# A change to a kernel

A Trainium2 kernel in raw Bass. Each change is traced through the code before it is run; then its result is given, and at the end why.

## The inputs

The reference program's inputs, by name, type and shape:

~~~text
L0_attn_a_hidden_states: float32 [4, 256, 512]
L0_attn_a_w_attn: float32 [512, 1536]
L0_attn_a_b_attn: float32 [1536]
L0_attn_a_w_proj: float32 [512, 512]
L0_attn_a_b_proj: float32 [512]
L0_attn_b_w_gate: float32 [1376, 512]
L0_attn_b_w_up: float32 [1376, 512]
L0_attn_b_w_down: float32 [512, 1376]
L0_ffn_gate_w: float32 [513, 3]
L0_ffn_gate_b: float32 [3]
L0_ffn_w1: float32 [3, 512, 512]
L0_ffn_b1: float32 [3, 512]
L0_ffn_w2: float32 [3, 512, 512]
L0_ffn_b2: float32 [3, 512]
~~~

## The kernel

This version passes the check below. Parts that the changes do not touch are left out, as marked.

~~~python
from contextlib import ExitStack
import numpy as np
import concourse.bass as bass
from concourse import mybir
F32 = mybir.dt.float32
BF16 = mybir.dt.bfloat16
U16 = mybir.dt.uint16
I32 = mybir.dt.int32
ALU = mybir.AluOpType
ACT = mybir.ActivationFunctionType
AX = mybir.AxisListType
P = 128
# ... lines 13 to 23 left out
    def __init__(self, sem, per, credit=0):
        self.sem, self.per, self.credit = sem, per, credit
# ... lines 26 to 30 left out
def need(eng, signal, step, k):
    if isinstance(step, int) and signal.count(step, k) <= 0:
        return
    eng.wait_ge(signal.sem, signal.count(step, k))
# ... lines 35 to 38 left out
def shift(step, n):
    return Step(step.var, step.mul, step.add + n) if isinstance(step, Step) else step + n
# ... lines 41 to 56 left out
class FFNSignals:
    def __init__(self, sig, name, E):
        self.row = sig(name + "_row", 1)
# ... lines 60 to 67 left out
        self.y_add = sig(name + "_y_add", 1, credit=1)
        self.b2_add = sig(name + "_b2_add", E)
class MLPSignals:
    def __init__(self, sig, picks, slow):
        self.turned = sig("mlp_turned", 1)
        self.kept = sig("mlp_kept", 1)
        self.row = sig("mlp_row", 1)
# ... lines 75 to 80 left out
        self.pick = sig("mlp_pick", picks)
        self.check = sig("mlp_check", 1)
# ... lines 83 to 87 left out
        self.y_add = sig("mlp_y_add", 1, credit=1)
# ... lines 89 to 111 left out
def build(nc, x_in, w_attn, b_attn, w_proj, b_proj, w_gate, w_up, w_down,
          gate_w, gate_b, w1_in, b1_in, w2_in, b2_in, k_alibi, q_alibi, out, stop=None):
    B, S, D = x_in.shape
    H = k_alibi.shape[1]
    HD = D // H
    KC = D // P
    T = B * S // P
    TB = S // P
    E = w1_in.shape[0]
    I = w_gate.shape[0]
# ... lines 122 to 124 left out
    HT = D // P
# ... lines 126 to 135 left out
    with ExitStack() as ctx:
        def sem(name):
            return ctx.enter_context(nc.semaphore(name))
        def sig(name, per, credit=0):
            return Signal(sem(name), per, credit)
# ... lines 141 to 162 left out
        NBIAS = 3 * D + D + E * D
        bias3 = sb("bias3", [P, NBIAS], BF16)
        B_ATTN, B_PROJ, B_1 = 0, 3 * D, 4 * D
# ... lines 166 to 179 left out
        ones32 = sb("ones32", [P, P], F32)
# ... lines 181 to 196 left out
        failed = sb("failed", [P, 1], F32)
# ... lines 198 to 202 left out
        wqkv = sb("wqkv", [P, KC, 3 * D], F32)
        qk_tok = sb("qk_tok", [P, TB, 2 * D], F32)
        parts = sb("parts", [P, 2, 3, HT, S], BF16)
        resid = sb("resid", [P, 2, 2 * S], F32)
        gathered_end = at[0]
        wproj = sb("wproj", [P, KC, D], F32)
        actT = sb("actT", [P, KC, S], F32)
# ... lines 210 to 226 left out
        b_raw = sb("b_raw", [P, NBIAS], F32)
# ... lines 228 to 230 left out
        w1_sb = sb("w1_sb", [P, E, KC, D], F32)
        w2_sb = sb("w2_sb", [P, E, KC, D], F32)
# ... lines 233 to 235 left out
        hT = sb("hT", [P, 2, KC, P], F32, h_sb_at)
        funs = sb("funs", [P, 2, 3, D], F32)
        act_tok = sb("act_tok", [P, 2, 2, D], F32)
        aT = sb("aT", [P, 2, KC, P], F32)
# ... lines 240 to 243 left out
        wgT = sb("wgT", [P, KC, I], F32, region[0])
        wuT = sb("wuT", [P, KC, I], F32, region[1])
# ... lines 246 to 248 left out
        down_raw = sb("down_raw", [P, KC, I], F32, arena)
        assert 4 * KC * I <= 4 * E * KC * D
# ... lines 251 to 255 left out
        at_prodT = max(at[0], 0)
        prodT = sb("prodT", [P, IC, P], F32, at_prodT)
        assert at_prodT + 4 * IC * P <= region[0], (at_prodT + 4 * IC * P, region[0])
        ps = ctx.enter_context(nc.psum_tensor("ps", [P, 8, 512], F32))
        x_first, x_rest = sem("x_first"), sem("x_rest")
        wqkv_in, wproj_in, alibi_in, bias_in = sem("wqkv_in"), sem("wproj_in"), sem("alibi_in"), sem("bias_in")
        consts, ident_ok, bits_set = sem("consts"), sem("ident_ok"), sem("bits_set")
        bias_cut, bias_zero, bias_in2 = sem("bias_cut"), sem("bias_zero"), sem("bias_in2")
        Signal.waits = sem("waits")
        stat = sig("stat", 2 * TB)
        rstd_ok = sig("rstd_ok", 2)
# ... lines 267 to 272 left out
        tr_ps = sig("tr_ps", 4)
        part1 = sig("part1", 4)
# ... lines 275 to 281 stand in the diff
        s_ps = sig("s_ps", NG)
        max_ok = sig("max_ok", 2 * NG)
# ... lines 284 to 299 left out
        route1, route2 = RouteSignals(sig, "route1", E), RouteSignals(sig, "route2", E)
        ffn1, ffn2 = FFNSignals(sig, "ffn1", E), FFNSignals(sig, "ffn2", E)
        SLOW = 1 + 4 * BITS + 8
        PICKS = 1 + 3 * (PROBES - 1) + 10
        mlp = MLPSignals(sig, PICKS, SLOW)
        gate_in, w12_in = sem("gate_in"), sem("w12_in")
        mlp_w_in, down_in, w12_in2 = sem("mlp_w_in"), sem("down_in"), sem("w12_in2")
        out_done = sem("out_done")
        cuts = nc.dram_tensor("cuts", (2, 3, D, S), BF16, kind="Internal").ap()
        x_v = x_in.rearrange("b (j p) d -> p (b j) d", p=P)
        out_v = out.rearrange("b (j p) d -> p (b j) d", p=P)
        gate_v = gate_row[:, :].rearrange("p (d e) -> p d e", e=E)
# ... lines 312 to 315 left out
        check_ps = ps[0:1, 7, 0:1]
        up_ps = ps[:, 3:6, :].rearrange("p b n -> p (b n)")[:, 0:I]
        ROW_BANK, CHECK_BANK, PROD_BANK, Y_BANK = 6, 7, (6, 7, 6), 7
        block = ctx.enter_context(nc.Block())
# ... lines 320 to 325 stand in the diff
            sp.dma_start(x_sb[:, TB:T, :], x_v[:, TB:T, :]).then_inc(x_rest, 16)
            sp.dma_start(kst[TROWS:MROWS, :, :].bitcast(U16), k_alibi).then_inc(alibi_in, 16)
            sp.dma_start(qst[TROWS:SROWS, :, :].bitcast(U16), q_alibi).then_inc(alibi_in, 16)
            sp.dma_start(gate_row[:, :], gate_w.rearrange("d e -> (d e)").partition_broadcast(P)).then_inc(gate_in, 16)
            sp.dma_start(gate_bias[:, :], gate_b.partition_broadcast(P)).then_inc(gate_in, 16)
            sp.dma_start(b2_row[:, :, :].rearrange("p e n -> p (e n)"),
# ... lines 332 to 344 stand in the diff
                            sp.dma_start(
                                stack[HD * t:HD * t + HD, hs, :],
                                cuts[side, term[1 - side]].rearrange("(h d) t -> d h t", d=HD)[:, hs, :],
                            ).then_inc(scat[half].sem, 16)
            gather(0, -1)
            with sp.Fori(0, B - 1) as b:
                gather(b + 1, b)
            need(sp, qkv_ps, B - 1, 3 * TB)
            for half in range(2):
                need(sp, scat[half], B - 1, scat[half].per)
            for e in range(E):
                sp.dma_start(w1_sb[:, e], w1_in[e].rearrange("(c p) n -> p c n", p=P)).then_inc(w12_in, 16)
            for e in range(E):
                sp.dma_start(w2_sb[:, e], w2_in[e].rearrange("(c p) n -> p c n", p=P)).then_inc(w12_in, 16)
            need(sp, y_ps, B - 1, TB)
            full = I // P * P
            for raw, w in ((gate_raw, w_gate), (up_raw, w_up)):
                sp.dma_start(raw[:, 0:I // P, :], w[0:full].rearrange("(c p) n -> p c n", p=P)).then_inc(mlp_w_in, 16)
                if full < I:
                    sp.dma_start(raw[0:I - full, I // P, :], w[full:I]).then_inc(mlp_w_in, 16)
            if stop == 0:
                need(sp, x_add, B - 1, TB)
                sp.dma_start(out_v, x_sb[:, :, :]).then_inc(out_done, 16)
                sp.wait_ge(out_done, 16)
                sp.wait_ge(w12_in, 96)
                sp.wait_ge(mlp_w_in, 64)
                return
            if stop == 1:
                need(sp, ffn1.b2_add, T - 1, E)
                sp.dma_start(out_v, x_sb[:, :, :]).then_inc(out_done, 16)
                sp.wait_ge(out_done, 16)
                sp.wait_ge(mlp_w_in, 64)
                return
            need(sp, ffn1.pre, T - 1, 2)
            sp.dma_start(down_raw[:, :, :], w_down.rearrange("(c p) n -> p c n", p=P)).then_inc(down_in, 16)
            need(sp, mlp.turned, 3 * IC - 1, 1)
            for e in range(E):
                sp.dma_start(w1_sb[:, e], w1_in[e].rearrange("(c p) n -> p c n", p=P)).then_inc(w12_in2, 16)
            if stop == 2:
                need(sp, mlp.y_add, T - 1, 1)
                sp.dma_start(out_v, x_sb[:, :, :]).then_inc(out_done, 16)
                sp.wait_ge(out_done, 16)
                sp.wait_ge(w12_in2, 48)
                return
            for n in range(T):
                need(sp, ffn2.b2_add, n, E)
                sp.dma_start(out_v[:, n, :], x_sb[:, n, :]).then_inc(out_done, 16)
            sp.wait_ge(out_done, 16 * T)
        @block.gpsimd
        def _(pool):
# ... lines 395 to 400 left out
            def constants():
# ... lines 402 to 404 left out
                nc.gpsimd.memset(ones32[:, :], 1.0).then_inc(consts, 1)
# ... lines 406 to 419 left out
                nc.gpsimd.tensor_tensor(text[:, :], ones32[:, :], vision[:, :], ALU.subtract).then_inc(consts, 1)
# ... lines 421 to 424 left out
            def ln(b):
                need_apart(pool, stat, b, 2 * TB)
                nc.gpsimd.tensor_scalar(spread[:, :], moments[:, :, 1], EPS, None, ALU.add).then_inc(rstd_ok.sem, 1)
                need(pool, rstd_ok, b, 1)
# ... lines 429 to 435 stand in the diff
                                            parts[:, side, 1, 2 * pair:2 * pair + 2, :], ALU.subtract
                                            ).then_inc(part3.sem, 1)
# ... lines 438 to 467 left out
            def take_row(ffn, n, i, before):
                need(pool, before.rows, n, 1)
                need_apart(pool, ffn.hT_ps, shift(n, -2), 1)
                nc.gpsimd.tensor_copy(h_cur[:, i, :], h_all[:, index(n), :]).then_inc(ffn.row.sem, 1)
# ... lines 472 to 482 left out
            ffn_pool(ffn1, norm2, norm3)
# ... lines 484 to 495 left out
            ffn_pool(ffn2, norm4, None)
        @block.scalar
        def _(act):
            act.sem_inc(route1.mag.sem, 1)
            act.sem_inc(route2.mag.sem, 1)
# ... lines 501 to 509 stand in the diff
                for j in range(TB):
                    need(act, hT_ps, b, j + 1)
                    nc.scalar.copy(actT[:, :, j * P:(j + 1) * P],
                                   work[j].rearrange("p (c t) -> p c t", c=KC)).then_inc(hT_ok.sem, 1)
                for j in range(TB):
                    need(act, qkv_ps, b, 3 * j + 1)
                    nc.scalar.mul(qk_tok[:, j, 0:D], work[j % 2], SCALE).then_inc(qv_out.sem, 1)
                    need(act, qkv_ps, b, 3 * j + 3)
                    nc.scalar.copy(v_stage[:, j, :], work[j % 2]).then_inc(qv_out.sem, 1)
            def maxima(b):
# ... lines 520 to 522 left out
                need(act, nmT_ok, b, 1)
                for m in range(MAX_PARTS):
                    act.dma_start(qst[SROWS + m:SROWS + m + 1, :, :],
# ... lines 526 to 532 stand in the diff
                    if f >= 1:
                        second_part(b, f - 1)
# ... lines 535 to 541 stand in the diff
            def attend(b):
                for g in range(NG):
                    need(act, sT_ps, b, g + 1)
# ... lines 545 to 548 left out
                for j in range(TB):
                    need(act, oT_ps, b, j + 1)
                    nc.scalar.copy(actT[:, :, j * P:(j + 1) * P],
                                   work[j].rearrange("p (c t) -> p c t", c=KC)).then_inc(oT_ok.sem, 1)
            def magnitudes(norm, route, step):
                need(act, norm.rows, step, 1)
                t = index(step)
                need(act, route.mag, shift(step, -1), 1)
                nc.scalar.activation(abs_junk[:, :], h_all[:, t, :], ACT.Abs,
                                     accum_out=abs_sum[:, bass.ds(t, 1)]).then_inc(route.mag.sem, 1)
            project(0)
            cut(0, range(4))
            with act.Fori(0, B - 1) as b:
                project(b + 1)
# ... lines 563 to 567 left out
            for t in range(T - 2 * TB):
                magnitudes(norm2, route1, t)
            attend(B - 1)
            for t in range(T - 2 * TB, T):
                magnitudes(norm2, route1, t)
            if stop == 0:
                return
            def route_act(route):
                need(act, route.shifted, 0, 1)
                nc.scalar.activation(tiny[:, 10, :], tiny[:, 0, :], ACT.Exp).then_inc(route.exp.sem, 1)
            def functions(ffn, n, i, s):
                need(act, ffn.pre, n, s + 1)
                need(act, ffn.mix, shift(n, -1), 4 * (s + 1))
# ... lines 581 to 584 left out
            def ffn_act_step(ffn, n, i, back, front, mid):
                if back:
                    for s in range(2):
                        need(act, ffn.aT_ps, shift(n, -2), s + 1)
                        nc.scalar.copy(aT[:, s, :, :], ps[:, 4 + s, :].rearrange("p (c t) -> p c t", c=KC)
                                       ).then_inc(ffn.aT.sem, 1)
                if front:
                    need(act, ffn.hT_ps, n, 1)
                    nc.scalar.copy(hT[:, i, :, :], ps[:, 7, :].rearrange("p (c t) -> p c t", c=KC)
                                   ).then_inc(ffn.hT.sem, 1)
                if mid:
                    functions(ffn, shift(n, -1), 1 - i, 1)
                if front:
# ... lines 598 to 606 left out
            route_act(route1)
            ffn_act(ffn1)
# ... lines 609 to 612 left out
            for u in range(3 * IC):
                need(act, mlp.turned, u, 1)
                c, n = u % IC, rows_of(u)
                if u < 2 * IC:
                    nc.scalar.copy((wgT, wuT)[u // IC][:, :, c * P:c * P + n],
                                   ps[:, u % 6, :].rearrange("p (c t) -> p c t", c=KC)[:, :, 0:n]
# ... lines 619 to 621 left out
            def gate_act(n, i):
                need(act, mlp.hT_ps, n, 1)
                nc.scalar.copy(hT[:, i, :, :], ps[:, ROW_BANK, :].rearrange("p (c t) -> p c t", c=KC)
                               ).then_inc(mlp.hT.sem, 1)
            def sizes(n):
                need(act, mlp.gate, n, 1)
                need(act, mlp.prod, shift(n, -1), 3)
                need(act, mlp.slow, shift(n, -1), SLOW)
# ... lines 630 to 633 left out
            def mlp_act_step(n, i, back, front):
                if front:
                    gate_act(shift(n, 1), 1 - i)
                if front:
                    sizes(shift(n, 1))
                if back:
                    magnitudes(norm4, route2, shift(n, -1))
# ... lines 641 to 647 left out
            magnitudes(norm4, route2, T - 1)
            if stop == 2:
                return
            route_act(route2)
            ffn_act(ffn2)
        @block.vector
        def _(dve):
            def ln(b, first):
# ... lines 656 to 664 left out
                                            rstd[:, j:j + 1], ALU.subtract, ALU.mult).then_inc(h_ok.sem, 1)
            def keys(b, j):
                need(dve, qkv_ps, b, 3 * j + 2)
# ... lines 668 to 674 stand in the diff
                    r = resid[:, f % 2, :].rearrange("p (h t) -> p h t", h=2)
                    nc.vector.tensor_tensor(r, work[f % 2].rearrange("p (h t) -> p h t", h=2),
                                            parts[:, side, 0, 2 * pair:2 * pair + 2, :],
# ... lines 678 to 699 left out
            def second_norm(b, j, part):
# ... lines 701 to 705 left out
                else:
                    logit_rows(norm2, route1, t)
# ... lines 708 to 743 left out
            def logit_rows(norm, route, step):
                need(dve, norm.rows, step, 1)
                t = index(step)
                for e in range(E):
                    need(dve, route.logit, step, e)
                    nc.vector.scalar_tensor_tensor(out=junk[:, :], in0=h_all[:, t, :], scalar=1.0,
                                                   in1=gate_v[:, 0:D, e], op0=ALU.mult, op1=ALU.mult,
                                                   accum_out=logits[:, t, e:e + 1]).then_inc(route.logit.sem, 1)
            def cut_bias(lo, hi, n):
                r = t = b_raw[0:65, lo:hi]
                nc.vector.tensor_copy(b_p1[0:65, lo:hi], r).then_inc(bias_cut, 1)
                dve.wait_ge(bias_cut, n + 1)
                nc.vector.tensor_tensor(t, r, b_p1[0:65, lo:hi], ALU.subtract).then_inc(bias_cut, 1)
                dve.wait_ge(bias_cut, n + 2)
                nc.vector.tensor_copy(b_p2[0:65, lo:hi], t).then_inc(bias_cut, 1)
                nc.vector.tensor_copy(bias3[0:1, lo:hi], b_p1[0:1, lo:hi]).then_inc(bias_cut, 1)
                dve.wait_ge(bias_cut, n + 3)
                nc.vector.tensor_copy(bias3[32:33, lo:hi], b_p2[32:33, lo:hi]).then_inc(bias_cut, 1)
                nc.vector.tensor_tensor(bias3[64:65, lo:hi], t[64:65], b_p2[64:65, lo:hi],
                                        ALU.subtract).then_inc(bias_cut, 1)
            nc.vector.memset(b_raw[0:65, :], 0.0).then_inc(bias_zero, 1)
            nc.vector.memset(bias3[0:65, :], 0.0).then_inc(bias_zero, 1)
            dve.sem_inc(x_add.sem, TB)
            dve.sem_inc(route1.logit.sem, 1)
            dve.sem_inc(route2.logit.sem, 1)
            dve.wait_ge(x_first, 16)
            ln(0, True)
            dve.wait_ge(bias_in, 48)
            dve.wait_ge(bias_zero, 2)
            cut_bias(B_ATTN, B_ATTN + 3 * D, 0)
# ... lines 774 to 779 left out
            dve.wait_ge(gate_in, 48)
# ... lines 781 to 796 left out
            def route_dve(route):
                done = [0]
                def link(ins):
                    done[0] += 1
                    ins.then_inc(route.chain.sem, 1)
                    dve.wait_ge(route.chain.sem, done[0])
                def row(i, n):
                    return tiny[:, i, 0:n]
                tt, ts = nc.vector.tensor_tensor, nc.vector.tensor_scalar
                need(dve, route.logit, T - 1, E)
                need(dve, route.sums, 0, 1)
                ratio, vis = row(3, B), row(4, B)
                link(ts(vis, ps[:, 6, 0:B], 1.0 / (VISION * D), 1e-8, ALU.mult, ALU.add))
                link(nc.vector.reciprocal(row(5, B), vis))
                link(nc.vector.scalar_tensor_tensor(out=ratio, in0=ps[:, 6, B:2 * B], scalar=1.0 / ((S - VISION) * D),
                                                    in1=row(5, B), op0=ALU.mult, op1=ALU.mult))
                rg = row(6, B * E).rearrange("p (b e) -> p b e", b=B)
# ... lines 814 to 816 left out
                lg = row(7, T * E).rearrange("p (t e) -> p t e", t=T)
                link(tt(lg.rearrange("p (b j) e -> p b j e", b=B), logits[:, :, :].rearrange("p (b j) e -> p b j e", b=B),
                        rg.unsqueeze(2).broadcast_to([P, B, TB, E]), ALU.add))
                link(nc.vector.tensor_reduce(row(8, T), lg, AX.X, ALU.max))
                tt(row(0, T * E).rearrange("p (t e) -> p t e", t=T), lg,
                   row(8, T).unsqueeze(2).broadcast_to([P, T, E]), ALU.subtract).then_inc(route.shifted.sem, 1)
                need(dve, route.exp, 0, 1)
                ex = row(10, T * E).rearrange("p (t e) -> p t e", t=T)
                link(nc.vector.tensor_reduce(row(8, T), ex, AX.X, ALU.add))
                link(nc.vector.reciprocal(row(11, T), row(8, T)))
                p = row(12, T * E).rearrange("p (t e) -> p t e", t=T)
                link(tt(p, ex, row(11, T).unsqueeze(2).broadcast_to([P, T, E]), ALU.mult))
                pf = p.rearrange("p (b j) e -> p b j e", b=B)[:, :, 0, :]
                ab, ac, bc = row(14, B), row(15, B), row(16, B)
# ... lines 831 to 833 left out
                rank = row(17, E * B).rearrange("p (e b) -> p e b", e=E)
# ... lines 835 to 839 left out
                sel = row(19, 2 * E * B)
                for s_ in range(2):
                    link(ts(sel[:, s_ * E * B:(s_ + 1) * E * B], row(17, E * B), float(s_), None, ALU.is_equal))
# ... lines 843 to 845 left out
                nc.vector.tensor_copy(row(20, T * E).bitcast(BF16)[:, 0:2 * E * B], sel).then_inc(route.rank.sem, 1)
                a, b, c = p[:, :, 0], p[:, :, 1], p[:, :, 2]
                top = row(13, 2 * T).rearrange("p (s t) -> p s t", s=2)
                link(tt(row(14, T), a, b, ALU.max))
                link(tt(row(15, T), a, b, ALU.min))
                link(tt(top[:, 0, :], row(14, T), c, ALU.max))
                link(tt(row(16, T), row(14, T), c, ALU.min))
                link(tt(top[:, 1, :], row(15, T), row(16, T), ALU.max))
                link(tt(row(17, T), top[:, 0, :], top[:, 1, :], ALU.add))
                link(ts(row(17, T), row(17, T), 1e-8, None, ALU.add))
                link(nc.vector.reciprocal(row(18, T), row(17, T)))
                link(tt(top, top, row(18, T).unsqueeze(1).broadcast_to([P, 2, T]), ALU.mult))
                need(dve, route.spread, 0, 1)
# ... lines 859 to 865 left out
                ts(coef[:, :, :, 2], coef[:, :, :, 2], 0.5, None, ALU.mult).then_inc(route.coef.sem, 1)
                need(dve, route.coef, 0, 1)
# ... lines 868 to 883 left out
            def finish(ffn, n, after, route):
# ... lines 885 to 887 left out
                nc.vector.tensor_tensor(x, ps[:, 6, :], x, ALU.add).then_inc(ffn.y_add.sem, 1)
                need(dve, ffn.y_add, n, 1)
# ... lines 890 to 895 left out
            def ffn_dve_step(ffn, n, i, after, back, front, mid):
                if mid:
                    mix(ffn, shift(n, -1), 1 - i, 1)
                if back:
                    finish(ffn, shift(n, -2), after, None)
                if front:
                    mix(ffn, n, i, 0)
            def ffn_dve(ffn, after):
                dve.sem_inc(ffn.y_add.sem, 1)
# ... lines 905 to 911 left out
            route_dve(route1)
            ffn_dve(ffn1, norm3)
            if stop == 1:
                return
            def search(n):
                k = [0]
                def link(ins):
                    ins.then_inc(mlp.pick.sem, 1)
                    k[0] += 1
                    need(dve, mlp.pick, n, k[0])
# ... lines 922 to 933 left out
                need_apart(dve, mlp.prodT_ps, shift(n, -1), 3)
                link(nc.vector.scalar_tensor_tensor(out=mlp_prod[:, :], in0=mlp_size[:, :], scalar=guess[:, :],
                                                    in1=mlp_size[:, :], op0=ALU.is_lt, op1=ALU.mult))
                need_apart(dve, mlp.pick, n, k[0])
# ... lines 938 to 940 left out
                need_apart(dve, mlp.pick, n, k[0])
# ... lines 942 to 947 left out
                link(nc.vector.tensor_scalar(failed[:, :], cut_count[:, :], float(KEEP), None, ALU.not_equal))
                assert k[0] == PICKS, (k[0], PICKS)
            def product(n):
# ... lines 951 to 955 left out
                need_apart(dve, mlp.check, n, 1)
                nc.vector.tensor_copy(failures[0:1, :], check_ps).then_inc(mlp.prod.sem, 1)
# ... lines 958 to 963 left out
            def search_bits(n):
# ... lines 965 to 997 left out
                link(nc.vector.scalar_tensor_tensor(out=mlp_flag[:, :], in0=mlp_size[:, :], scalar=cut,
                                                    in1=mlp_flag[:, :], op0=ALU.is_ge, op1=ALU.subtract))
# ... lines 1000 to 1009 stand in the diff
            dve.sem_inc(mlp.y_add.sem, 1)
            dve.wait_ge(bits_set, BITS + 17)
# ... lines 1012 to 1019 stand in the diff
                    need(dve, mlp.prodT_ps, n, k + 1)
                    chunks = min(4, IC - 4 * k)
# ... lines 1022 to 1029 left out
                                       ).then_inc(mlp.prodT.sem, 1)
            mlp_dve_step(0, 0, False)
            with dve.Fori(0, T // 2 - 1) as b:
# ... lines 1033 to 1039 stand in the diff
            ffn_dve(ffn2, None)
        @block.tensor
        def _(pe):
            def biased(out_ap, at_col, first):
                return nc.tensor.matmul(out_ap, ones16[0:65, :], bias3[0:65, at_col:at_col + D], start=first, stop=False)
            def turn_rows(b):
                need(pe, h_ok, b, TB)
                for j in range(TB):
                    need(pe, x_add, b - 2, j + 1)
                    for c in range(KC):
# ... lines 1050 to 1056 stand in the diff
                elif j == 0 and n == 1:
                    need(pe, hT_ok, b, 2)
                elif (j, n) in ((0, 2), (1, 1), (1, 2)):
                    need(pe, qv_out, b, {(0, 2): 1, (1, 1): 2, (1, 2): 3}[(j, n)])
# ... lines 1061 to 1079 stand in the diff
                    elif f == 1:
                        need(pe, qv_out, b, 4)
                    elif f == 2:
# ... lines 1083 to 1086 left out
                    for i in range(2):
                        for j in range(TB):
                            m = nc.tensor.transpose(
                                work[f % 2][:, i * S + j * P:i * S + (j + 1) * P],
                                qk_tok[:, j, side * D + (2 * pair + i) * P:side * D + (2 * pair + i + 1) * P],
                                ident[:, :])
                    m.then_inc(tr_ps.sem, 1)
            def masked(bank, mask, cols):
                return nc.tensor.matmul(cols, ident16[:, :], mask, start=True, stop=False, skip_group_check=True)
            def diagonal(mask, n):
                return mask[:, :].unsqueeze(1).broadcast_to([P, n, P])
            def scores(b, between):
                for g in range(NG):
# ... lines 1100 to 1104 left out
                    nc.tensor.matmul(sl[:, 0, :].rearrange("p (h k) -> p h k", h=G), ident16[:, :], diagonal(maskS, G),
                                     start=True, stop=False, skip_group_check=True)
                    for s in range(2):
                        nc.tensor.matmul(sl[:, 1 + s, :].rearrange("p (h k) -> p h k", h=2)[:, :, P:S], ident16[:, :],
                                         diagonal(maskS, 2), start=True, stop=False, skip_group_check=True)
                    for i in range(G):
                        h = g * G + i
                        nc.tensor.matmul(sl[:, 0, i * P:(i + 1) * P], qst[0:SROWS, h, 0:P],
                                         kst[0:SROWS, h, 0:P], start=False, stop=True, skip_group_check=True)
                        m = nc.tensor.matmul(sl[:, 1 + i // 2, (i % 2) * S:(i % 2 + 1) * S],
                                             qst[0:SROWS, h, P:S], kst[0:SROWS, h, :],
                                             start=False, stop=True, skip_group_check=True)
# ... lines 1117 to 1125 left out
            def scores_t(b, g):
# ... lines 1127 to 1129 left out
                nc.tensor.matmul(sl[:, 0, :].rearrange("p (h k) -> p h k", h=G), ident16[:, :], diagonal(maskT, G),
                                 start=True, stop=False, skip_group_check=True)
                for s in range(2):
                    nc.tensor.matmul(sl[:, 1 + s, :].rearrange("p (h k) -> p h k", h=2)[:, :, 0:P], ident16[:, :],
                                     diagonal(maskT, 2), start=True, stop=False, skip_group_check=True)
                for i in range(G):
                    h = g * G + i
                    nc.tensor.matmul(sl[:, 0, i * P:(i + 1) * P], kst[0:MROWS, h, P:S],
                                     qst[0:MROWS, h, P:S], start=False, stop=True, skip_group_check=True)
                    m = nc.tensor.matmul(sl[:, 1 + i // 2, (i % 2) * S:(i % 2 + 1) * S],
                                         kst[0:MROWS, h, 0:P], qst[0:MROWS, h, :],
                                         start=False, stop=True, skip_group_check=True)
                m.then_inc(sT_ps.sem, 1)
            def weigh(b, g):
                need(pe, exp_ok, b, g + 1)
                w = work[g % 2]
                for i in range(G):
                    h = g * G + i
                    nc.tensor.matmul(w[32 * i:32 * i + 2 * HD, 0:S], v_ones[:, 0, h, :],
                                     probsT[:, g % 2, D + i * S:D + (i + 1) * S],
                                     start=True, stop=False, tile_position=(0, 32 * i), skip_group_check=True)
                for i in range(G):
                    h = g * G + i
                    m = nc.tensor.matmul(w[32 * i:32 * i + 2 * HD, P:S], v_ones[:, 1, h, :],
                                         probsT[:, g % 2, i * P:(i + 1) * P],
                                         start=False, stop=True, tile_position=(0, 32 * i), skip_group_check=True)
                m.then_inc(pv_ps.sem, 1)
            def back(b, g):
# ... lines 1158 to 1162 left out
            def attend(b, last):
                need(pe, nm_in, b, nm_in.per)
                need(pe, v_copy, b, 1)
                for g in range(NG + 2):
# ... lines 1167 to 1177 left out
                    if g >= 2:
                        back(b, g - 2)
                need(pe, norm_ok, b, NG)
                for j in range(TB):
                    for c in range(KC):
# ... lines 1183 to 1185 left out
                for j in range(TB):
                    need(pe, oT_ok, b, j + 1)
                    for c in range(KC):
                        nc.tensor.matmul(work[j], actT[:, c, j * P:(j + 1) * P], wproj[:, c, :],
                                         start=(c == 0), stop=False)
                    nc.tensor.matmul(work[j], ones16[0:65, :], bias3[0:65, B_PROJ:B_PROJ + D],
# ... lines 1192 to 1199 stand in the diff
            pe.wait_ge(wproj_in, 16)
            pe.wait_ge(bias_cut, 12)
            with pe.Fori(0, B - 1) as b:
                def between(g):
                    if g == 0:
                        turn_rows(b + 1)
                    elif g <= 3 * TB:
                        project_part(b + 1, (g - 1) // 3, (g - 1) % 3)
# ... lines 1208 to 1217 left out
            def route_pe(route):
                need(pe, route.mag, T - 1, 1)
                first, second = abs_sum[:, 0:T:2], abs_sum[:, 1:T:2]
                nc.tensor.matmul(ps[:, 6, 0:B], vision[:, :], first, start=True, stop=True, skip_group_check=True)
                nc.tensor.matmul(ps[:, 6, B:2 * B], text[:, :], first, start=True, stop=False, skip_group_check=True)
                nc.tensor.matmul(ps[:, 6, B:2 * B], ones32[:, :], second, start=False, stop=True,
                                 skip_group_check=True).then_inc(route.sums.sem, 1)
# ... lines 1225 to 1231 stand in the diff
                        need(pe, ffn.mix, m, 4 * s + 4)
                        for c in range(KC):
                            last = nc.tensor.transpose(ps[:, 4 + s, c * P:(c + 1) * P],
                                                       act_tok[:, i, s, c * P:(c + 1) * P], ident[:, :])
                        last.then_inc(ffn.aT_ps.sem, 1)
                if front:
                    need(pe, ffn.row, n, 1)
                    for c in range(KC):
                        last = nc.tensor.transpose(ps[:, 7, c * P:(c + 1) * P], h_cur[:, i, c * P:(c + 1) * P],
                                                   ident[:, :])
                    last.then_inc(ffn.hT_ps.sem, 1)
                if back:
                    for s in range(2):
                        e = pe.value_load(experts[0:1, s, expert_of(m)], min_val=0, max_val=E - 1)
                        if s == 0:
                            need(pe, ffn.y_add, shift(m, -1), 1)
                        need(pe, ffn.aT, m, s + 1)
                        for c in range(KC):
                            last = nc.tensor.matmul(ps[:, 6, :], aT[:, s, c, :], w2_sb[:, e, c, :],
# ... lines 1251 to 1256 stand in the diff
                            need(pe, ffn.hT, n, 1)
                        for c in range(KC):
                            nc.tensor.matmul(ps[:, 2 * i + s, :], hT[:, i, c, :], w1_sb[:, e, c, :],
                                             start=(c == 0), stop=False)
                        nc.tensor.matmul(ps[:, 2 * i + s, :], ones16[0:65, :],
                                         bias1[0:65, e, :], start=False, stop=True).then_inc(ffn.pre.sem, 1)
            def expert_of(n):
                if isinstance(n, Step):
# ... lines 1265 to 1281 stand in the diff
                pe.wait_ge(mlp_w_in, 64)
                for u in range(3 * IC):
                    which, c = divmod(u, IC)
                    n = min(P, I - c * P)
                    if which == 2 and c == 0:
                        pe.wait_ge(down_in, 16)
                    need(pe, mlp.kept, u - 6, 1)
                    for k in range(KC):
# ... lines 1290 to 1297 left out
            def wide(first_bank, n_hT, w, signal):
                for q in range(0, I, D):
                    m = min(D, I - q)
                    for c in range(KC):
                        last = nc.tensor.matmul(ps[:, first_bank + q // D, 0:m], hT[:, n_hT, c, :], w[:, c, q:q + m],
                                                start=(c == 0), stop=(c == KC - 1))
                last.then_inc(signal.sem, 1)
            def mlp_turn_row(n, i):
                need(pe, mlp.row, n, 1)
                for c in range(KC):
                    last = nc.tensor.transpose(ps[:, ROW_BANK, c * P:(c + 1) * P],
                                               h_cur[:, i, c * P:(c + 1) * P], ident[:, :])
                last.then_inc(mlp.hT_ps.sem, 1)
            def mlp_gate(n, i):
# ... lines 1312 to 1330 stand in the diff
                    if k == 0 and front:
                        need(pe, mlp.hT, shift(n, 1), 1)
                    elif k == 2:
                        need(pe, mlp.prodT, n, 1)
                    for c in range(4 * k, min(4 * k + 4, IC)):
                        m = min(P, I - c * P)
                        last = nc.tensor.transpose(ps[0:m, PROD_BANK[k], (c - 4 * k) * P:(c - 4 * k + 1) * P],
                                                   mlp_prod[:, c * P:c * P + m], ident[:, :])
                    last.then_inc(mlp.prodT_ps.sem, 1)
                for c in range(IC):
                    m = min(P, I - c * P)
                    if c == 0:
                        need(pe, mlp.prodT, n, 2)
                    elif c == 8:
                        need(pe, mlp.prodT, n, 3)
                    elif c == IC - 1:
                        need(pe, mlp.prodT, n, 4)
                    last = nc.tensor.matmul(ps[:, Y_BANK, :], prodT[0:m, c, :], wdT[0:m, c, :],
                                            start=(c == 0), stop=(c == IC - 1))
                last.then_inc(mlp.y_ps.sem, 1)
            turn_weights()
            need(pe, mlp.kept, 3 * IC - 1, 1)
# ... lines 1353 to 1359 stand in the diff
                    mlp_pe_step(Step(b, 2, 2 + i), i, True)
            mlp_pe_step(T - 2, 0, True)
# ... lines 1362 to 1370 stand in the diff
def kernel(**inputs):
    import concourse.bacc as bacc
# ... lines 1373 to 1375 left out
    B, S, D = arrays["in_" + _INS[0]].shape
# ... lines 1377 to 1383 left out
~~~

## The check

Each version is built for the chip and then run in the instruction-level simulator with its race detector on. The run must end, and the outputs must be finite and agree with the reference within bounds. A version can fail by a data race, a semaphore race, a deadlock, NaN or inf, wrong values, a read of memory that it has not written, or a refusal by the build. The simulator fills memory that was never written with NaN and refuses most reads of bytes that still belong to an earlier tile.

## Change 1, to the kernel above

~~~diff
--- before.py
+++ after.py
@@ -275,7 +275,7 @@
         res1 = sig("res1", 4)
         part2 = sig("part2", 4)
         part3 = sig("part3", 4)
-        cuts_out = sig("cuts_out", 32)
+        cuts_out = sig("cuts_out", 16 * 12)
         scat = [sig(f"scat{half}", 16 * 2 * len(TERMS)) for half in range(2)]
         GHALF = NG // 2
         v_copy = sig("v_copy", 1)
@@ -320,6 +320,10 @@
         @block.sync
         def _(sp):
             sp.dma_start(x_sb[:, 0:TB, :], x_v[:, 0:TB, :]).then_inc(x_first, 16)
+            sp.wait_ge(bias_zero, 1)
+            for i in range(3):
+                sp.dma_start(b_raw[32 * i:32 * i + 1, B_ATTN:B_ATTN + 3 * D],
+                             b_attn.rearrange("(a n) -> a n", a=1)).then_inc(bias_in, 16)
             wa = w_attn.rearrange("(c p) n -> p c n", p=P)
             for c in range(KC):
                 sp.dma_start(wqkv[:, c, :], wa[:, c, :]).then_inc(wqkv_in, 16)
@@ -332,13 +336,16 @@
                          b2_in.rearrange("e n -> (e n)").partition_broadcast(P)).then_inc(gate_in, 16)
             sp.dma_start(wproj[:, :, :], w_proj.rearrange("(c p) n -> p c n", p=P)).then_inc(wproj_in, 16)
             def gather(b, before):
-                for side in range(2):
-                    need(sp, part3, b, 2 * side + 2)
-                    sp.dma_start(cuts[side].rearrange("m (g p) t -> p (m g) t", p=P),
-                                 parts[:, side, :, :, :].rearrange("p m g t -> p (m g) t")).then_inc(cuts_out.sem, 16)
-                need(sp, cuts_out, b, 32)
+                for f in range(4):
+                    side, pair = f % 2, f // 2
+                    half_rows = slice(pair * D // 2, (pair + 1) * D // 2)
+                    need(sp, part3, b, f + 1)
+                    for m in range(3):
+                        sp.dma_start(cuts[side, m, half_rows].rearrange("(g p) t -> p g t", p=P),
+                                     parts[:, side, m, 2 * pair:2 * pair + 2, :]).then_inc(cuts_out.sem, 16)
                 for half in range(2):
                     need(sp, sT_ps, before, (half + 1) * GHALF)
+                    need(sp, cuts_out, b, 16 * 6 * (half + 1))
                     hs = slice(half * H // 2, (half + 1) * H // 2)
                     for side, stack in enumerate((qst, kst)):
                         for t, term in enumerate(TERMS):
@@ -429,7 +436,7 @@
                 nc.gpsimd.tensor_tensor(rstd[:, :], spread[:, :], neg_half[:, :], ALU.pow).then_inc(rstd_ok.sem, 1)
             def cut(b):
                 for f in range(4):
-                    side, pair = f // 2, f % 2
+                    side, pair = f % 2, f // 2
                     need(pool, part2, b, f + 1)
                     r = resid[:, f % 2, :].rearrange("p (h t) -> p h t", h=2)
                     nc.gpsimd.tensor_tensor(parts[:, side, 2, 2 * pair:2 * pair + 2, :], r,
@@ -501,9 +508,6 @@
             act.wait_ge(bias_zero, 1)
             for i in range(3):
                 row = b_raw[32 * i:32 * i + 1]
-                act.dma_start(row[:, B_ATTN:B_ATTN + 3 * D], b_attn.rearrange("(a n) -> a n", a=1)).then_inc(bias_in, 16)
-            for i in range(3):
-                row = b_raw[32 * i:32 * i + 1]
                 act.dma_start(row[:, B_PROJ:B_PROJ + D], b_proj.rearrange("(a n) -> a n", a=1)).then_inc(bias_in2, 16)
                 act.dma_start(row[:, B_1:B_1 + E * D], b1_in.rearrange("(a e) n -> a (e n)", a=1)).then_inc(bias_in2, 16)
             def project(b):
@@ -526,7 +530,7 @@
                                   nmaxT[m * H:(m + 1) * H, :]).then_inc(nm_in.sem, 16)
             def cut(b, fs):
                 for f in fs:
-                    side, pair = f // 2, f % 2
+                    side, pair = f % 2, f // 2
                     need(act, tr_ps, b, f + 1)
                     nc.scalar.copy(parts[:, side, 0, 2 * pair:2 * pair + 2, :],
                                    work[f % 2].rearrange("p (h t) -> p h t", h=2)).then_inc(part1.sem, 1)
@@ -535,7 +539,7 @@
                 if 3 in fs:
                     second_part(b, 3)
             def second_part(b, f):
-                side, pair = f // 2, f % 2
+                side, pair = f % 2, f // 2
                 need(act, res1, b, f + 1)
                 nc.scalar.copy(parts[:, side, 1, 2 * pair:2 * pair + 2, :],
                                resid[:, f % 2, :].rearrange("p (h t) -> p h t", h=2)).then_inc(part2.sem, 1)
@@ -668,7 +672,7 @@
                 nc.vector.tensor_copy(qk_tok[:, j, D:2 * D], work[1 - j % 2]).then_inc(k_out.sem, 1)
             def residues(b):
                 for f in range(4):
-                    side, pair = f // 2, f % 2
+                    side, pair = f % 2, f // 2
                     need(dve, part1, b, f + 1)
                     if f >= 2:
                         need(dve, part3, b, f - 1)
@@ -1000,10 +1004,11 @@
                 link(nc.vector.tensor_tensor(mlp_prod[:, :], mlp_s[:, :], up_ps, ALU.mult))
                 link(nc.vector.tensor_tensor(mlp_prod[:, :], mlp_prod[:, :], mlp_flag[:, :], ALU.mult))
                 assert k[0] == SLOW
-            def mlp_finish(n, i):
+            def mlp_add(n):
                 need(dve, mlp.y_ps, n, 1)
                 x = x_sb[:, index(n), :]
                 nc.vector.tensor_tensor(x, ps[:, Y_BANK, :], x, ALU.add).then_inc(mlp.y_add.sem, 1)
+            def mlp_finish(n):
                 need_apart(dve, mlp.y_add, n, 1)
                 norm(norm4, n)
                 logit_rows(norm4, route2, n)
@@ -1012,8 +1017,10 @@
             def mlp_dve_step(n, i, back):
                 search(n)
                 if back:
-                    mlp_finish(shift(n, -1), 1 - i)
+                    mlp_add(shift(n, -1))
                 product(n)
+                if back:
+                    mlp_finish(shift(n, -1))
                 keep_product(n)
             def keep_product(n):
                 for k in range(3):
@@ -1033,7 +1040,8 @@
                 for i in range(2):
                     mlp_dve_step(Step(b, 2, 1 + i), 1 - i, True)
             mlp_dve_step(T - 1, 1, True)
-            mlp_finish(T - 1, 1)
+            mlp_add(T - 1)
+            mlp_finish(T - 1)
             if stop == 2:
                 return
             route_dve(route2)
@@ -1050,7 +1058,7 @@
                         m = nc.tensor.transpose(work[j][:, c * P:(c + 1) * P],
                                                 h_sb[:, j, c * P:(c + 1) * P], ident[:, :])
                     m.then_inc(hT_ps.sem, 1)
-            def project_part(b, j, n, wait_bias=None):
+            def project_part(b, j, n, first=False):
                 w = work[(3 * j + n) % 2]
                 if j == 0 and n == 0:
                     need(pe, hT_ok, b, 1)
@@ -1061,19 +1069,17 @@
                 else:
                     need(pe, k_out, b, 1)
                 for c in range(KC):
+                    if first:
+                        pe.wait_ge(wqkv_in, 16 * (c + 1))
                     nc.tensor.matmul(w, actT[:, c, j * P:(j + 1) * P], wqkv[:, c, n * D:(n + 1) * D],
                                      start=(c == 0), stop=False)
-                if wait_bias:
-                    wait_bias()
+                if first:
+                    pe.wait_ge(bias_cut, 6)
                 nc.tensor.matmul(w, ones16[0:65, :], bias3[0:65, B_ATTN + n * D:B_ATTN + (n + 1) * D],
                                  start=False, stop=True).then_inc(qkv_ps.sem, 1)
-            def project(b, wait_bias):
-                for j in range(TB):
-                    for n in range(3):
-                        project_part(b, j, n, wait_bias if (j, n) == (0, 0) else None)
             def turn(b, before, fs):
                 for f in fs:
-                    side, pair = f // 2, f % 2
+                    side, pair = f % 2, f // 2
                     if f == 0:
                         need(pe, qv_out, b, 3)
                         need(pe, k_out, b, 2)
@@ -1192,8 +1198,9 @@
                                      start=False, stop=True).then_inc(y_ps.sem, 1)
             pe.wait_ge(ident_ok, 4)
             turn_rows(0)
-            pe.wait_ge(wqkv_in, 16 * KC)
-            project(0, lambda: pe.wait_ge(bias_cut, 6))
+            for j in range(TB):
+                for n in range(3):
+                    project_part(0, j, n, first=(j == 0 and n == 0))
             pe.wait_ge(consts, 11)
             turn(0, -1, range(4))
             pe.wait_ge(alibi_in, 32)
@@ -1225,7 +1232,7 @@
                 need(pe, route.rank, 0, 1)
                 nc.tensor.matmul(ps[:, 6, 0:2 * E * B], first_row[:, :], tiny[:, 20, :].bitcast(BF16)[:, 0:2 * E * B],
                                  start=True, stop=True).then_inc(route.spread.sem, 1)
-            def ffn_pe_step(ffn, n, i, back, front):
+            def ffn_pe_step(ffn, n, i, back, front, weights=lambda: None):
                 m = shift(n, -2)
                 if back:
                     for s in range(2):
@@ -1251,6 +1258,7 @@
                                                     start=(s == 0 and c == 0), stop=(s == 1 and c == KC - 1))
                     last.then_inc(ffn.y_ps.sem, 1)
                 if front:
+                    weights()
                     for s in range(2):
                         e = pe.value_load(experts[0:1, s, expert_of(n)], min_val=0, max_val=E - 1)
                         if s == 0:
@@ -1265,17 +1273,17 @@
                     b = n.var + n.add // 2
                     return bass.ds(b, 1)
                 return slice(n // 2, n // 2 + 1)
-            def ffn_pe(ffn, route):
-                ffn_pe_step(ffn, 0, 0, False, True)
+            def ffn_pe(ffn, w1_here, w2_here, w2_count):
+                ffn_pe_step(ffn, 0, 0, False, True, lambda: pe.wait_ge(w1_here, 48))
                 ffn_pe_step(ffn, 1, 1, False, True)
+                pe.wait_ge(w2_here, w2_count)
                 with pe.Fori(0, T // 2 - 1) as b:
                     for i in range(2):
                         ffn_pe_step(ffn, Step(b, 2, 2 + i), i, True, True)
                 ffn_pe_step(ffn, T, 0, True, False)
                 ffn_pe_step(ffn, T + 1, 1, True, False)
-            pe.wait_ge(w12_in, 96)
             route_pe(route1)
-            ffn_pe(ffn1, route1)
+            ffn_pe(ffn1, w12_in, w12_in, 96)
             if stop == 1:
                 return
             def turn_weights():
@@ -1312,19 +1320,24 @@
                 need(pe, mlp.hT, n, 1)
                 need(pe, mlp.silu, shift(n, -1), 1)
                 wide(0, i, wgT, mlp.gate)
-            def mlp_pe_step(n, i, front):
+            def check(n):
+                need(pe, mlp.pick, n, PICKS)
+                need(pe, mlp.y_add, shift(n, -1), 1)
+                nc.tensor.matmul(check_ps, failed[:, :], ones32[:, 0:1], start=True, stop=True,
+                                 skip_group_check=True).then_inc(mlp.check.sem, 1)
+            def mlp_pe_step(n, i, front, early=True):
                 if front:
                     need(pe, mlp.prodT, shift(n, -1), 4)
                     mlp_turn_row(shift(n, 1), 1 - i)
                 need(pe, mlp.prod, shift(n, -1), 3)
                 need(pe, mlp.slow, shift(n, -1), SLOW)
                 wide(3, i, wuT, mlp.up)
-                need(pe, mlp.pick, n, PICKS)
-                need(pe, mlp.y_add, shift(n, -1), 1)
-                nc.tensor.matmul(check_ps, failed[:, :], ones32[:, 0:1], start=True, stop=True,
-                                 skip_group_check=True).then_inc(mlp.check.sem, 1)
+                if early:
+                    check(n)
                 if front:
                     mlp_gate(shift(n, 1), 1 - i)
+                if not early:
+                    check(n)
                 need(pe, mlp.prod, n, 3)
                 need(pe, mlp.slow, n, SLOW)
                 for k in range(3):
@@ -1353,7 +1366,7 @@
             need(pe, ffn1.y_add, T - 1, 1)
             mlp_turn_row(0, 0)
             mlp_gate(0, 0)
-            mlp_pe_step(0, 0, True)
+            mlp_pe_step(0, 0, True, early=False)
             mlp_pe_step(1, 1, True)
             with pe.Fori(0, T // 2 - 2) as b:
                 for i in range(2):
@@ -1362,9 +1375,8 @@
             mlp_pe_step(T - 1, 1, False)
             if stop == 2:
                 return
-            pe.wait_ge(w12_in2, 48)
             route_pe(route2)
-            ffn_pe(ffn2, route2)
+            ffn_pe(ffn2, w12_in2, w12_in, 96)
 _INS = ["L0_attn_a_hidden_states", "L0_attn_a_w_attn", "L0_attn_a_b_attn", "L0_attn_a_w_proj", "L0_attn_a_b_proj",
         "L0_attn_b_w_gate", "L0_attn_b_w_up", "L0_attn_b_w_down", "L0_ffn_gate_w", "L0_ffn_gate_b",
         "L0_ffn_w1", "L0_ffn_b1", "L0_ffn_w2", "L0_ffn_b2"]
~~~

### Trace

1. Hunks in order.
- `cuts_out` per-trip count: 32 becomes 16 * 12 = 192.
- Sync queue: waits `bias_zero` for 1, then three `b_attn` loads into rows 0, 32, 64 of `b_raw`, on `bias_in`.
- `gather`: twelve DRAM stores instead of two, and waits on `cuts_out` at 96 and 192, one per half.
- `cut` (pool and act), `second_part`, `residues`, `turn`: `side, pair` become `f % 2, f // 2`.
- Act queue: the `b_attn` loads go.
- DVE: `mlp_finish` splits into `mlp_add` and `mlp_finish`, with `product` between them.
- PE `project_part`: waits `wqkv_in` at `16 * (c + 1)` per chunk in the first part, then `bias_cut` 6; `project` goes, and so does the single wait `16 * KC`.
- PE `ffn_pe_step`, `ffn_pe`: the wait on `w12_in` 96 splits into 48 before the first w1 use and 96 before the loop; for ffn2, `w12_in2` 48 and `w12_in` 96.
- PE `mlp_pe_step`: `check` becomes a function, placed after `mlp_gate` when n = 0.

2. Bias loads. The writer before them is `memset(b_raw[0:65, :], 0.0).then_inc(bias_zero, 1)`, the first of two increments from one engine, so the value 1 stands for the `b_raw` memset. Three loads give 48, and DVE waits `bias_in` 48, the full sum. The act loads of B_PROJ and B_1 touch other columns. Closed.

3. Relabelled f. f = 0, 1, 2, 3 gives (side, pair) = (0,0), (1,0), (0,1), (1,1). All five users change the same way. `resid[:, f % 2]` and `work[f % 2]` depend on f only, and the wait `part3` f - 1 in `residues` for f >= 2 still frees the slot of f - 2. Values and slots agree.

4. Shapes of the stores. With D = 512 (KC = 4, HT = 4), pair 0 gives rows 0:256 and pair 1 rows 256:512. `cuts[side, m, half_rows]` rearranged is [128, 2, S], and `parts[:, side, m, 2*pair:2*pair+2, :]` is [128, 2, S]. Each pair gives 2 sides * 3 terms = 6 stores, 96 counts. Legal and in bounds.

5. Does the value 96 of `cuts_out` mean that pair 0 has landed? On trip 0 the sync queue runs f = 0..3, waits only on `part3` between them, and issues all twelve stores. Only then comes `need(sp, cuts_out, b, 16 * 6 * (half + 1))` with half = 0, value 96. At that time up to twelve stores are in flight, able to add 192. Nothing on the queue withholds the f = 2, 3 stores until 96 is reached. The Trainium skill's DMA page states that completion is not FIFO per issuing engine, and that DMAs in flight on one semaphore can fill each other's count. So 96 can be made of, say, 80 from pair 0 and 16 from pair 1. The next DMA reads `cuts[...]` rows of heads 0..H/2, rows 0:256, possibly before one of the pair 0 stores lands. The old text waited for 32 of 32, which no mixture could meet. On trip b the same holds at 192b + 96. This is open, and is a fault.

6. Does the same pattern stand at `wqkv_in`? The sync queue issues, for c in 0..3, `dma_start(wqkv[:, c, :], ...).then_inc(wqkv_in, 16)` with no wait between them. PE now waits 16, reads chunk 0; waits 32, reads chunk 1; then 48, and 64. The first three are intermediate totals of four DMAs in flight. The 16 can be reached by chunk 1's increments, or by a few engines' increments from each chunk, while part of chunk 0 is missing. Only 64 is unambiguous, and it now stands before chunk 3 alone. Removing `pe.wait_ge(wqkv_in, 16 * KC)` removed the guard. This is the earliest faulty wait on PE, just after `turn_rows(0)`.

7. And `w12_in`? Three w1 loads and three w2 loads all go to `w12_in`, back to back. `lambda: pe.wait_ge(w1_here, 48)` for ffn1 asks for 48 of a possible 96, so increments of w2 can count for it. The following matmul reads `w1_sb[:, e]`. The same fault again. `w12_in2` has only three loads, so 48 is full there, and ffn2's `w12_in` 96 is long since met; w2 is not reloaded, and `down_raw` is asserted to fit within the size of one weight buffer.

8. MLP reorder on DVE. For trip n, `mlp_add(n-1)` reads bank 7 and increments `y_add`. `check(n)` on PE waits `y_add` n - 1 before writing `check_ps` in bank 7, and `product(n)` waits `check`. The addition still stands ahead of `product`, so no cycle forms there. `mlp_finish` follows with `need_apart(dve, mlp.y_add, n, 1)` and uses `x_sb`, outside PSUM.

9. `early=False` at n = 0. `mlp_gate(1, 1)` waits `mlp.hT` for 1 and `mlp.silu` for 0 before `check(0)`. Act's `gate_act(1)` needs only `hT_ps`, given by `mlp_turn_row(1, 1)` earlier in the same step. The line that increments `silu` is left out. No printed dependency of it on `check` appears, and bank 6 and bank 7 writers keep PE order. No fault is established.

10. Reuse of `cuts` in the next trip. The first store of b + 1 now needs `part3` only 1 instead of 2. The lines by which `turn` waits on the previous trip are partly left out, so this stays undecided and carries no weight.

11. Weighing. Three waits ask for an intermediate total of several unordered DMAs on one semaphore: `wqkv_in` at 16, 32, 48; `cuts_out` at 96; `w12_in` at 48. The first met is `wqkv_in` 16. The bytes read behind it are also unguarded, which would be a data race, but the cause is the wait itself, which different increments can satisfy, so the forecast is a semaphore race at the wait on `wqkv_in`. Some chance remains that the check treats one queue's DMAs as ordered.

Verdict before the run: it fails with a semaphore race (chance of passing: 10 in 100).

### Result

The version failed with a semaphore race.

~~~text
SemaphoreRace: PE (I-3432) waits for semaphore $102 wqkv_in >= 16, which can be met by SP (I-145) (incremented it to 16) and also by SP (I-148) (incremented it to 64): on hardware the wait may pass after either.
~~~

## Trying a fix

Step 6 found it: the message's 16 (I-145) and 64 (I-148) belong to SP's loads sharing `wqkv_in`. Each chunk needs its own semaphore. Steps 5 and 7 name the same slip: `cuts_out` needs a wait before the pair 1 stores, and the w2 loads need a semaphore apart.

~~~diff
--- before.py
+++ after.py
@@ -259,5 +259,6 @@
         ps = ctx.enter_context(nc.psum_tensor("ps", [P, 8, 512], F32))
         x_first, x_rest = sem("x_first"), sem("x_rest")
-        wqkv_in, wproj_in, alibi_in, bias_in = sem("wqkv_in"), sem("wproj_in"), sem("alibi_in"), sem("bias_in")
+        wqkv_in = [sem(f"wqkv_in{c}") for c in range(KC)]
+        wproj_in, alibi_in, bias_in = sem("wproj_in"), sem("alibi_in"), sem("bias_in")
         consts, ident_ok, bits_set = sem("consts"), sem("ident_ok"), sem("bits_set")
         bias_cut, bias_zero, bias_in2 = sem("bias_cut"), sem("bias_zero"), sem("bias_in2")
@@ -303,5 +304,5 @@
         PICKS = 1 + 3 * (PROBES - 1) + 10
         mlp = MLPSignals(sig, PICKS, SLOW)
-        gate_in, w12_in = sem("gate_in"), sem("w12_in")
+        gate_in, w12_in, w2_loaded = sem("gate_in"), sem("w12_in"), sem("w2_loaded")
         mlp_w_in, down_in, w12_in2 = sem("mlp_w_in"), sem("down_in"), sem("w12_in2")
         out_done = sem("out_done")
@@ -327,5 +328,5 @@
             wa = w_attn.rearrange("(c p) n -> p c n", p=P)
             for c in range(KC):
-                sp.dma_start(wqkv[:, c, :], wa[:, c, :]).then_inc(wqkv_in, 16)
+                sp.dma_start(wqkv[:, c, :], wa[:, c, :]).then_inc(wqkv_in[c], 16)
             sp.dma_start(x_sb[:, TB:T, :], x_v[:, TB:T, :]).then_inc(x_rest, 16)
             sp.dma_start(kst[TROWS:MROWS, :, :].bitcast(U16), k_alibi).then_inc(alibi_in, 16)
@@ -340,4 +341,6 @@
                     side, pair = f % 2, f // 2
                     half_rows = slice(pair * D // 2, (pair + 1) * D // 2)
+                    if f == 2:
+                        need(sp, cuts_out, b, 16 * 6)
                     need(sp, part3, b, f + 1)
                     for m in range(3):
@@ -363,5 +366,5 @@
                 sp.dma_start(w1_sb[:, e], w1_in[e].rearrange("(c p) n -> p c n", p=P)).then_inc(w12_in, 16)
             for e in range(E):
-                sp.dma_start(w2_sb[:, e], w2_in[e].rearrange("(c p) n -> p c n", p=P)).then_inc(w12_in, 16)
+                sp.dma_start(w2_sb[:, e], w2_in[e].rearrange("(c p) n -> p c n", p=P)).then_inc(w2_loaded, 16)
             need(sp, y_ps, B - 1, TB)
             full = I // P * P
@@ -374,5 +377,6 @@
                 sp.dma_start(out_v, x_sb[:, :, :]).then_inc(out_done, 16)
                 sp.wait_ge(out_done, 16)
-                sp.wait_ge(w12_in, 96)
+                sp.wait_ge(w12_in, 48)
+                sp.wait_ge(w2_loaded, 48)
                 sp.wait_ge(mlp_w_in, 64)
                 return
@@ -1071,5 +1075,5 @@
                 for c in range(KC):
                     if first:
-                        pe.wait_ge(wqkv_in, 16 * (c + 1))
+                        pe.wait_ge(wqkv_in[c], 16)
                     nc.tensor.matmul(w, actT[:, c, j * P:(j + 1) * P], wqkv[:, c, n * D:(n + 1) * D],
                                      start=(c == 0), stop=False)
@@ -1284,5 +1288,5 @@
                 ffn_pe_step(ffn, T + 1, 1, True, False)
             route_pe(route1)
-            ffn_pe(ffn1, w12_in, w12_in, 96)
+            ffn_pe(ffn1, w12_in, w2_loaded, 48)
             if stop == 1:
                 return
@@ -1377,5 +1381,5 @@
                 return
             route_pe(route2)
-            ffn_pe(ffn2, w12_in2, w12_in, 96)
+            ffn_pe(ffn2, w12_in2, w2_loaded, 48)
 _INS = ["L0_attn_a_hidden_states", "L0_attn_a_w_attn", "L0_attn_a_b_attn", "L0_attn_a_w_proj", "L0_attn_a_b_proj",
         "L0_attn_b_w_gate", "L0_attn_b_w_up", "L0_attn_b_w_down", "L0_ffn_gate_w", "L0_ffn_gate_b",
~~~

Each `wqkv_in[c]` now counts one load, and 48 is the full sum on both weight semaphores. The first six stores alone can meet 96 on `cuts_out`, since SP issues the other six after that wait. The patch adds four semaphores with KC = 4. A left-out line may still use an old name or total, and the reuse of `cuts` and `parts`, or the moved MLP steps, may hide a fault. A pass is likelier than not. Chance of passing: 76 in 100.

The patched version passed the check.

The run confirms the per-chunk waits on `wqkv_in[c]`; the patched version was not run on a chip. The patch cures the fault. At `cuts_out` it adds more order than needed: SP holds the pair 1 stores until pair 0 has landed and gives up that overlap, which one semaphore per pair would keep. The `cuts_out` and `w2_loaded` hunks were not tested alone.

## Why change 1 failed

The deciding rule comes from the Trainium skill's DMA page: completion is not FIFO per issuing engine, and two DMAs in flight on one semaphore can fill each other's count. Before the change the single wait on `16 * KC` protected the chunks, since no mixture can meet the whole sum early. A chip would be exposed too: that page reports stale data measured on trn2 in this pattern. This kernel on a chip was not run.

The trace in hindsight. The forecast was right. Step 6 decided it, naming the wait on 16 and the removed `16 * KC`.

The result settles step 11's doubt for this wait: the check does not take the completions of one queue's DMAs as ordered. The faults of steps 5 and 7 were not reported, since the run ended first. The patched version has neither: the pair 1 stores are issued only after `cuts_out` has reached 96, and `w12_in` and `w2_loaded` are each waited at their full 48.

Steps 9 and 10 rested partly on left-out lines. The patched version keeps both arrangements, which clears them in the simulator only.

To carry over. When one wait for the total of several DMAs is split into waits for partial totals, check whether those DMAs are in flight together on the same semaphore. If they are, a partial total does not say which of them has landed.
